# A change to a kernel

A Trainium2 kernel in Tile for eight cores. Each change is traced through the code before it is run; then its result is given, and at the end why.

## The inputs

From the reference program:

~~~python
kernel_name = 'mk_seq_preln_d1_jaxref_r4_5f5f25'
~~~

The reference program's inputs, by name, type and shape, before any split over the cores:

~~~text
L0_attn_x: bfloat16 [4, 512, 512]
L0_attn_W_in: bfloat16 [2048, 512]
L0_attn_conv_w: bfloat16 [1024, 1, 4]
L0_attn_conv_b: bfloat16 [1024]
L0_attn_W_out: bfloat16 [512, 1024]
L0_attn_W_mlp1: bfloat16 [2048, 512]
L0_attn_W_mlp2: bfloat16 [512, 2048]
L0_ffn_gate_w: bfloat16 [16, 512]
L0_ffn_gate_b: bfloat16 [16]
L0_ffn_w1: bfloat16 [16, 352, 512]
L0_ffn_b1: bfloat16 [16, 352]
L0_ffn_w2: bfloat16 [16, 512, 352]
L0_ffn_b2: bfloat16 [16, 512]
L0_ffn_w3: bfloat16 [16, 352, 512]
L0_ffn_b3: bfloat16 [16, 352]
L0_ffn_ws1: bfloat16 [704, 512]
L0_ffn_bs1: bfloat16 [704]
L0_ffn_ws2: bfloat16 [512, 704]
L0_ffn_bs2: bfloat16 [512]
L0_ffn_ws3: bfloat16 [704, 512]
L0_ffn_bs3: bfloat16 [704]
~~~

## The kernel

This version passes the check below.

~~~python
import numpy as np
import concourse.bass as bass
from concourse import mybir
BF = mybir.dt.bfloat16
F32 = mybir.dt.float32
AF = mybir.ActivationFunctionType
ALU = mybir.AluOpType
P = 128
D = 512
T = 256
E = 16
H = 352
HS = 704
EPS = 1e-5
def input_shard_spec():
    return {}
def kernel(tc, ins, outs):
    nc = tc.nc
    x_in = ins["L0_attn_x"][:].rearrange("b t d -> (b t) d")
    w_in = ins["L0_attn_W_in"]
    conv_w = ins["L0_attn_conv_w"]
    conv_b = ins["L0_attn_conv_b"]
    w_out = ins["L0_attn_W_out"]
    w_m1 = ins["L0_attn_W_mlp1"]
    w_m2 = ins["L0_attn_W_mlp2"]
    out = outs[0]
    ident_d = nc.inline_tensor(np.eye(P, dtype=np.float32), name="ident_tab")
    mask_d = nc.inline_tensor(
        np.repeat((np.arange(8) % 2).astype(np.float32)[:, None], 4, axis=1), name="halo_tab"
    )
    pid = nc.scalar.partition_id()
    from contextlib import ExitStack
    with ExitStack() as st:
        const = st.enter_context(tc.sbuf_pool(name="const", bufs=1))
        wa = st.enter_context(tc.sbuf_pool(name="wa", bufs=1))
        we = st.enter_context(tc.sbuf_pool(name="we", bufs=4))
        act = st.enter_context(tc.sbuf_pool(name="act", bufs=1))
        work = st.enter_context(tc.sbuf_pool(name="work", bufs=3))
        ps_acc = st.enter_context(tc.psum_pool(name="ps_acc", bufs=2))
        ps_mm = st.enter_context(tc.psum_pool(name="ps_mm", bufs=4))
        ps_tp = st.enter_context(tc.psum_pool(name="ps_tp", bufs=2))
        xt = act.tile([P, 2, D], BF, name="xt")
        nc.scalar.dma_start(
            out=xt[:], in_=x_in[bass.ds(pid * T, T), :].rearrange("(n p) d -> p n d", p=P)
        )
        xh = act.tile([4, D], BF, name="xh")
        nc.scalar.dma_start(out=xh[:], in_=x_in[bass.ds((pid // 2) * 512 + 252, 4), :])
        hm = const.tile([4, 1], F32, name="hm")
        nc.scalar.dma_start(out=hm[:], in_=mask_d[bass.ds(pid, 1), :].rearrange("o p -> p o"))
        identf = const.tile([P, P], F32, name="identf")
        nc.gpsimd.dma_start(out=identf[:], in_=ident_d[:, :])
        def wtile(name, cols, rows):
            return wa.tile([P, cols, rows], BF, name=name, tag=name)
        wiT = []
        for i in range(4):
            t = wtile(f"wiT{i}", 4, 512)
            nc.sync.dma_start_transpose(out=t[:], in_=w_in[i * 512 : (i + 1) * 512, :])
            wiT.append(t)
        woT = wtile("woT", 8, 512)
        nc.sync.dma_start_transpose(out=woT[:], in_=w_out[:, :])
        m1T = []
        for i in range(2):
            t = wtile(f"m1T{i}", 4, 1024)
            nc.sync.dma_start_transpose(out=t[:], in_=w_m1[i * 1024 : (i + 1) * 1024, :])
            m1T.append(t)
        m2T = []
        for i in range(2):
            t = wtile(f"m2T{i}", 8, 512)
            nc.sync.dma_start_transpose(out=t[:], in_=w_m2[:, i * 1024 : (i + 1) * 1024])
            m2T.append(t)
        s1T = wtile("s1T", 4, HS)
        nc.sync.dma_start_transpose(out=s1T[:], in_=ins["L0_ffn_ws1"][:, :])
        s3T = wtile("s3T", 4, HS)
        nc.sync.dma_start_transpose(out=s3T[:], in_=ins["L0_ffn_ws3"][:, :])
        s2T = wtile("s2T", 6, 512)
        nc.sync.dma_start_transpose(out=s2T[:, 0:5, :], in_=ins["L0_ffn_ws2"][:, 0:640])
        nc.sync.dma_start_transpose(out=s2T[:, 5:6, :], in_=ins["L0_ffn_ws2"][:, 576:704])
        w1f = ins["L0_ffn_w1"][:].rearrange("e h d -> (e h) d")
        w3f = ins["L0_ffn_w3"][:].rearrange("e h d -> (e h) d")
        w2f = ins["L0_ffn_w2"][:].rearrange("e d h -> (e d) h")
        def load_pair(q):
            a = we.tile([P, 4, 2 * H], BF, name="w1T", tag="w1T")
            nc.sync.dma_start_transpose(out=a[:], in_=w1f[q * 2 * H : (q + 1) * 2 * H, :])
            b = we.tile([P, 4, 2 * H], BF, name="w3T", tag="w3T")
            nc.sync.dma_start_transpose(out=b[:], in_=w3f[q * 2 * H : (q + 1) * 2 * H, :])
            c = we.tile([P, 3, 2 * D], BF, name="w2T", tag="w2T")
            nc.sync.dma_start_transpose(out=c[:, 0:2, :], in_=w2f[q * 2 * D : (q + 1) * 2 * D, 0:256])
            nc.sync.dma_start_transpose(out=c[:, 2:3, :], in_=w2f[q * 2 * D : (q + 1) * 2 * D, 224:352])
            nc.gpsimd.memset(c[0:32, 2, :], 0.0)
            return a, b, c
        half = const.tile([P, 3], F32, name="half")
        nc.vector.memset(half[:], 0.5)
        def inv_sqrt(dst, var):
            nc.vector.tensor_scalar_add(dst, var, EPS)
            nc.gpsimd.tensor_tensor(out=dst, in0=dst, in1=half[:, 0 : dst.shape[1]], op=ALU.pow)
            nc.vector.reciprocal(dst, dst)
        def rms_scale(dst, ss):
            nc.gpsimd.tensor_tensor(out=dst, in0=ss, in1=half[:, 0 : dst.shape[1]], op=ALU.pow)
            nc.vector.tensor_scalar_max(dst, dst, 1e-12)
            nc.vector.reciprocal(dst, dst)
        mv = act.tile([P, 3, 2], F32, name="mv")
        nc.vector.memset(mv[:], 1.0)
        st6 = act.tile([P, 3, 6], F32, name="st6")
        rows = const.tile([P, P], BF, name="rows")
        nc.vector.memset(rows[:], 0.0)
        for n in range(2):
            nc.vector.bn_stats(out=st6[:, n, :], in_=xt[:, n, :])
            nc.vector.bn_aggr(out=mv[:, n, :], in_=st6[:, n, :])
        nc.vector.bn_stats(out=st6[0:4, 2, :], in_=xh[:])
        nc.vector.bn_aggr(out=mv[0:4, 2, :], in_=st6[0:4, 2, :])
        r1 = act.tile([P, 3], F32, name="r1")
        inv_sqrt(r1[:], mv[:, :, 1])
        n2 = act.tile([P, 3], F32, name="n2")
        nc.vector.tensor_tensor(out=n2[:], in0=r1[:], in1=r1[:], op=ALU.mult)
        nc.vector.scalar_tensor_tensor(
            out=n2[:], in0=n2[:], scalar=float(D), in1=mv[:, :, 1], op0=ALU.mult, op1=ALU.mult
        )
        sc = act.tile([P, 3], F32, name="sc")
        rms_scale(sc[:], n2[:])
        nc.vector.scalar_tensor_tensor(
            out=sc[:], in0=sc[:], scalar=float(np.sqrt(D)), in1=r1[:], op0=ALU.mult, op1=ALU.mult
        )
        nc.vector.tensor_tensor(out=sc[0:4, 2:3], in0=sc[0:4, 2:3], in1=hm[:], op=ALU.mult)
        ident = const.tile([P, P], BF, name="ident")
        nc.vector.tensor_copy(ident[:], identf[:])
        nc.scalar.dma_start(out=rows[108:116, :], in_=conv_b[:].rearrange("(i p) -> i p", p=P))
        cwb = const.tile([P, 8, 4], BF, name="cwb")
        nc.scalar.dma_start(out=cwb[:], in_=conv_w[:].rearrange("(i p) o k -> p i (o k)", p=P))
        b1, b3 = ins["L0_ffn_b1"], ins["L0_ffn_b3"]
        for bi, b in enumerate((ins["L0_ffn_bs1"], ins["L0_ffn_bs3"])):
            r0 = 96 + bi * 6
            nc.scalar.dma_start(
                out=rows[r0 : r0 + 5, :], in_=b[0:640].rearrange("(i p) -> i p", p=P)
            )
            nc.scalar.dma_start(
                out=rows[r0 + 5 : r0 + 6, :], in_=b[576:704].rearrange("(i p) -> i p", p=P)
            )
        for bi, b in enumerate((b1, b3)):
            for i, o in enumerate((0, 128, 224)):
                nc.gpsimd.dma_start(
                    out=rows[bi * 48 + i * 16 : bi * 48 + i * 16 + 16, :], in_=b[:, o : o + 128]
                )
        gw = const.tile([E, D], BF, name="gw")
        nc.gpsimd.dma_start(out=gw[:], in_=ins["L0_ffn_gate_w"][:, :])
        gbb = const.tile([P, E], BF, name="gbb")
        nc.gpsimd.dma_start(
            out=gbb[:], in_=ins["L0_ffn_gate_b"][:].rearrange("(o e) -> o e", o=1).broadcast_to([P, E])
        )
        b2e = const.tile([E + 1, D], BF, name="b2e")
        nc.gpsimd.dma_start(out=b2e[0:E, :], in_=ins["L0_ffn_b2"][:, :])
        nc.gpsimd.dma_start(
            out=b2e[E : E + 1, :], in_=ins["L0_ffn_bs2"][:].rearrange("(o d) -> o d", o=1)
        )
        nc.gpsimd.memset(s2T[0:64, 5, :], 0.0)
        def transposes(dst, src, kparts=P):
            tp = ps_tp.tile([P, 4, P], BF, name="tp", tag="tp")
            for k in range(4):
                nc.tensor.transpose(
                    tp[:, k, 0:kparts], src[0:kparts, k * P : (k + 1) * P], ident[0:kparts, 0:kparts]
                )
            nc.vector.tensor_copy(dst, tp[:, :, 0:kparts])
        hT = act.tile([P, 4, T + 4], BF, name="hT")
        hh = act.tile([4, D], BF, name="hh")
        nc.vector.tensor_scalar(
            out=hh[:], in0=xh[:], scalar1=mv[0:4, 2, 0:1], scalar2=sc[0:4, 2:3],
            op0=ALU.subtract, op1=ALU.mult,
        )
        transposes(hT[:, :, 0:4], hh, 4)
        for n in range(2):
            h = work.tile([P, D], BF, name="h", tag="h")
            nc.vector.tensor_scalar(
                out=h[:], in0=xt[:, n, :], scalar1=mv[:, n, 0:1], scalar2=sc[:, n : n + 1],
                op0=ALU.subtract, op1=ALU.mult,
            )
            transposes(hT[:, :, 4 + n * P : 4 + (n + 1) * P], h)
        cw = const.tile([P, 8, 4], F32, name="cw")
        nc.vector.tensor_copy(cw[:], cwb[:])
        biasT = const.tile([P, P], F32, name="biasT")
        tpb = ps_tp.tile([P, 4, P], BF, name="tp", tag="tp")
        nc.tensor.transpose(tpb[:, 0, 0:32], rows[96:128, :], ident[96:128, 96:128])
        nc.vector.tensor_copy(biasT[:, 96:128], tpb[:, 0, 0:32])
        y0 = act.tile([P, 2, D], F32, name="y0", tag="ya")
        sx = act.tile([P, 8, T], BF, name="sx", tag="sxg")
        g = act.tile([P, 8, T], BF, name="g")
        for i in range(8):
            pm = ps_mm.tile([P, 512], F32, name="pm", tag="mm")
            wt = wiT[i // 4]
            for k in range(4):
                nc.tensor.matmul(
                    pm[:, 0 : T + 4], wt[:, k, (i % 4) * P : (i % 4 + 1) * P], hT[:, k, :],
                    start=(k == 0), stop=(k == 3),
                )
            xc = work.tile([P, T], F32, name="xc", tag="xc")
            nc.scalar.activation(
                xc[:], pm[:, 4 : T + 4], AF.Identity, bias=biasT[:, 108 + i : 109 + i],
                scale=cw[:, i, 3:4],
            )
            for j in range(3):
                nc.vector.scalar_tensor_tensor(
                    out=xc[:], in0=pm[:, 1 + j : 1 + j + T], scalar=cw[:, i, j : j + 1], in1=xc[:],
                    op0=ALU.mult, op1=ALU.add,
                )
            nc.scalar.activation(sx[:, i, :], xc[:], AF.Silu)
        for n in range(2):
            nc.gpsimd.tensor_scalar(
                out=y0[:, n, :], in0=xt[:, n, :], scalar1=mv[:, n, 0:1], scalar2=r1[:, n : n + 1],
                op0=ALU.subtract, op1=ALU.mult,
            )
        for i in range(0, 8, 2):
            pm = ps_mm.tile([P, 512], F32, name="pm", tag="mm")
            for ii in range(2):
                wt = wiT[2 + (i + ii) // 4]
                c0 = ((i + ii) % 4) * P
                for k in range(4):
                    nc.tensor.matmul(
                        pm[:, ii * T : (ii + 1) * T], wt[:, k, c0 : c0 + P], hT[:, k, 4:],
                        start=(k == 0), stop=(k == 3),
                    )
            sz = work.tile([P, 2, T], BF, name="sz", tag="sz")
            nc.scalar.activation(sz[:].rearrange("p a t -> p (a t)"), pm[:], AF.Silu)
            nc.vector.tensor_tensor(out=g[:, i : i + 2, :], in0=sx[:, i : i + 2, :], in1=sz[:], op=ALU.mult)
        gwT = const.tile([P, 4, E], BF, name="gwT")
        transposes(gwT[:], gw, E)
        tpb = ps_tp.tile([P, 4, P], BF, name="tp", tag="tp")
        nc.tensor.transpose(tpb[:, 0, 0:96], rows[0:96, :], ident[0:96, 0:96])
        nc.vector.tensor_copy(biasT[:, 0:96], tpb[:, 0, 0:96])
        gb = const.tile([P, E], F32, name="gb")
        nc.vector.tensor_copy(gb[:], gbb[:])
        x2 = act.tile([P, 2, D], F32, name="x2")
        ss2 = act.tile([P, 2], F32, name="ss2")
        h2T = act.tile([P, 4, T], BF, name="h2T", tag="xT")
        def wout(n):
            pa = ps_acc.tile([P, 512], F32, name="pa", tag="acc")
            for k in range(8):
                nc.tensor.matmul(
                    pa[:], g[:, k, n * P : (n + 1) * P], woT[:, k, :], start=(k == 0), stop=(k == 7)
                )
            nc.vector.tensor_tensor(out=x2[:, n, :], in0=pa[:], in1=y0[:, n, :], op=ALU.add)
            sq = act.tile([P, D], BF, name="sq", tag="sq")
            nc.scalar.activation(sq[:], x2[:, n, :], AF.Square, accum_out=ss2[:, n : n + 1])
            rms_scale(ss2[:, n : n + 1], ss2[:, n : n + 1])
            h = work.tile([P, D], BF, name="h", tag="h")
            nc.vector.tensor_scalar(
                out=h[:], in0=x2[:, n, :], scalar1=ss2[:, n : n + 1], scalar2=float(np.sqrt(D)),
                op0=ALU.mult, op1=ALU.mult,
            )
            return h
        r = act.tile([P, 16, T], BF, name="r")
        def mlp1(n):
            for i in range(0, 16, 4):
                pm = ps_mm.tile([P, 512], F32, name="pm", tag="mm")
                for ii in range(4):
                    wt = m1T[(i + ii) // 8]
                    c0 = ((i + ii) % 8) * P
                    for k in range(4):
                        nc.tensor.matmul(
                            pm[:, ii * P : (ii + 1) * P], wt[:, k, c0 : c0 + P],
                            h2T[:, k, n * P : (n + 1) * P], start=(k == 0), stop=(k == 3),
                        )
                rv = r[:, i : i + 4, n * P : (n + 1) * P]
                pv = pm[:].rearrange("p (a t) -> p a t", a=4)
                if (i // 4) % 2 == 0:
                    nc.scalar.activation(rv, pv, AF.Relu)
                else:
                    nc.vector.tensor_scalar_max(rv, pv, 0.0)
        h0 = wout(0)
        h1 = wout(1)
        transposes(h2T[:, :, 0:P], h0)
        mlp1(0)
        transposes(h2T[:, :, P:T], h1)
        mlp1(1)
        xo = act.tile([P, 2, D], F32, name="xo")
        xnT = act.tile([P, 4, T], BF, name="xnT", tag="xT")
        xn = act.tile([P, 2, D], BF, name="xn")
        st2 = act.tile([P, 2, 6], F32, name="st2")
        mv2 = act.tile([P, 2, 2], F32, name="mv2")
        r2 = act.tile([P, 2], F32, name="r2")
        for n in range(2):
            nc.vector.tensor_tensor(out=x2[:, n, :], in0=x2[:, n, :], in1=xt[:, n, :], op=ALU.add)
        def mlp2(n):
            pa = ps_acc.tile([P, 512], F32, name="pa", tag="acc")
            for k in range(16):
                nc.tensor.matmul(
                    pa[:], r[:, k, n * P : (n + 1) * P], m2T[k // 8][:, k % 8, :],
                    start=(k == 0), stop=(k == 15),
                )
            nc.vector.tensor_tensor(out=xo[:, n, :], in0=pa[:], in1=x2[:, n, :], op=ALU.add)
            nc.vector.bn_stats(out=st2[:, n, :], in_=xo[:, n, :])
            nc.vector.bn_aggr(out=mv2[:, n, :], in_=st2[:, n, :])
            inv_sqrt(r2[:, n : n + 1], mv2[:, n, 1:2])
            nc.vector.tensor_scalar(
                out=xn[:, n, :], in0=xo[:, n, :], scalar1=mv2[:, n, 0:1], scalar2=r2[:, n : n + 1],
                op0=ALU.subtract, op1=ALU.mult,
            )
        cext = act.tile([P, 2, E + 1], F32, name="cext")
        nc.vector.memset(cext[:], 1.0)
        cbf = act.tile([P, 2, E + 1], BF, name="cbf")
        cT = act.tile([E + 1, T], BF, name="cT")
        def router(n):
            pg = ps_mm.tile([P, 512], F32, name="pm", tag="mm")
            for k in range(4):
                nc.tensor.matmul(
                    pg[:, 0:E], xnT[:, k, n * P : (n + 1) * P], gwT[:, k, :], start=(k == 0), stop=(k == 3)
                )
            nm = work.tile([P, 1], F32, name="nm", tag="nm")
            nc.vector.reduce_max(nm[:], pg[:, 0:E], axis=mybir.AxisListType.X)
            nc.vector.tensor_scalar_mul(nm[:], nm[:], -1.0)
            ex = work.tile([P, E], F32, name="ex", tag="ex")
            sm = work.tile([P, 1], F32, name="sm", tag="sm")
            nc.scalar.activation(ex[:], pg[:, 0:E], AF.Exp, bias=nm[:], accum_out=sm[:])
            nc.vector.reciprocal(sm[:], sm[:])
            nc.vector.tensor_scalar_mul(ex[:], ex[:], sm[:])
            bi = work.tile([P, E], F32, name="bi", tag="bi")
            nc.vector.tensor_tensor(out=bi[:], in0=ex[:], in1=gb[:], op=ALU.add)
            m8 = work.tile([P, 8], F32, name="m8", tag="m8")
            nc.vector.max(m8[:], bi[:])
            nc.vector.scalar_tensor_tensor(
                out=cext[:, n, 0:E], in0=bi[:], scalar=m8[:, 5:6], in1=ex[:], op0=ALU.is_ge, op1=ALU.mult
            )
            nc.vector.tensor_copy(cbf[:, n, :], cext[:, n, :])
        def glu(pm, po, w, bcol1, bcol3, dst):
            s = work.tile([P, T], BF, name="s", tag="s")
            nc.scalar.activation(s[:, 0:w], pm[:, po : po + w], AF.Silu, bias=biasT[:, bcol1 : bcol1 + 1])
            nc.vector.scalar_tensor_tensor(
                out=dst, in0=pm[:, 256 + po : 256 + po + w], scalar=biasT[:, bcol3 : bcol3 + 1],
                in1=s[:, 0:w], op0=ALU.add, op1=ALU.mult,
            )
        gs = act.tile([P, 6, T], BF, name="gs", tag="sxg")
        SOFF = (0, 128, 256, 384, 512, 576)
        def shared1(n):
            for i in range(0, 6, 2):
                pm = ps_mm.tile([P, 512], F32, name="pm", tag="mm")
                for wi, wt in enumerate((s1T, s3T)):
                    for ii in range(2):
                        o = SOFF[i + ii]
                        c0 = wi * 256 + ii * P
                        for k in range(4):
                            nc.tensor.matmul(
                                pm[:, c0 : c0 + P], wt[:, k, o : o + P],
                                xnT[:, k, n * P : (n + 1) * P], start=(k == 0), stop=(k == 3),
                            )
                for ii in range(2):
                    glu(pm, ii * P, P, 96 + i + ii, 102 + i + ii, gs[:, i + ii, n * P : (n + 1) * P])
        mlp2(0)
        mlp2(1)
        transposes(xnT[:, :, 0:P], xn[:, 0, :])
        router(0)
        shared1(0)
        transposes(xnT[:, :, P:T], xn[:, 1, :])
        router(1)
        shared1(1)
        pairs = [load_pair(q) for q in range(E // 2)]
        for n in range(2):
            tp = ps_tp.tile([P, 4, P], BF, name="tp", tag="tp")
            nc.tensor.transpose(tp[0 : E + 1, 0, :], cbf[:, n, :], ident[:])
            nc.vector.tensor_copy(cT[:, n * P : (n + 1) * P], tp[0 : E + 1, 0, :])
        y = act.tile([P, 2, D], F32, name="y", tag="ya")
        yo = act.tile([P, 2, D], BF, name="yo")
        every = [wa.tile([P, 8, D], BF, name=f"every{n}", tag=f"m1T{n}") for n in range(2)]
        for n in range(2):
            pa = ps_acc.tile([P, 512], F32, name="pa", tag="acc")
            for k in range(6):
                nc.tensor.matmul(
                    pa[:], gs[:, k, n * P : (n + 1) * P], s2T[:, k, :], start=(k == 0), stop=False
                )
            nc.tensor.matmul(pa[:], cT[:, n * P : (n + 1) * P], b2e[:], start=False, stop=True)
            nc.vector.tensor_tensor(out=y[:, n, :], in0=pa[:], in1=xo[:, n, :], op=ALU.add)
        def hidden(e):
            w1T, w3T, w2T = pairs[e // 2]
            eo = (e % 2) * H
            ge = work.tile([P, 3, T], BF, name="ge", tag="ge")
            for i, o in enumerate((0, 128, 224)):
                pm = ps_mm.tile([P, 512], F32, name="pm", tag="mm")
                for wi, wt in enumerate((w1T, w3T)):
                    for k in range(4):
                        nc.tensor.matmul(
                            pm[:, wi * T : (wi + 1) * T], wt[:, k, eo + o : eo + o + P], xnT[:, k, :],
                            start=(k == 0), stop=(k == 3),
                        )
                glu(pm, 0, T, i * 16 + e, 48 + i * 16 + e, ge[:, i, :])
            return ge
        def second(e, ge, n):
            w2T = pairs[e // 2][2]
            pa = ps_acc.tile([P, 512], F32, name="pa", tag="acc")
            for k in range(3):
                nc.tensor.matmul(
                    pa[:], ge[:, k, n * P : (n + 1) * P], w2T[:, k, (e % 2) * D : (e % 2 + 1) * D],
                    start=(k == 0), stop=(k == 2),
                )
            dst = yo if e == E - 1 else y
            nc.vector.scalar_tensor_tensor(
                out=dst[:, n, :], in0=pa[:], scalar=cext[:, n, e : e + 1], in1=y[:, n, :],
                op0=ALU.mult, op1=ALU.add,
            )
        for e in range(E - 1):
            ge = hidden(e)
            for n in range(2):
                second(e, ge, n)
        with tc.collective(replica_groups=[list(range(8))], shared_outs=[every[0][:], every[1][:]], sems=2) as cc:
            ge = hidden(E - 1)
            for n in range(2):
                second(E - 1, ge, n)
                cc.remote_dma_broadcast_einops(
                    every[n][:], yo[:, n], remote_sem=cc.sems[n], repeat="R p f -> S p R f"
                )
            for n in range(2):
                cc.wait_inc(cc.sems[n], 16, acquire=[every[n][:]])
        of = out[:].rearrange("b t d -> (b t) d").rearrange("(r n p) d -> p r n d", r=8, p=P)
        for n in range(2):
            (nc.sync if n == 0 else nc.scalar).dma_start(out=of[:, :, n, :], in_=every[n][:])
~~~

## The check

Each version is built for the chip and then run in the instruction-level simulator with its race detector on. The run must end, and the outputs must be finite and agree with the reference within bounds. A version can fail by a data race, a semaphore race, a deadlock, NaN or inf, wrong values, a read of memory that it has not written, or a refusal by the build. The simulator fills memory that was never written with NaN and refuses most reads of bytes that still belong to an earlier tile. Tile gives a tile its slot at its first write; tiles of one tag take their slots in the order in which the code first writes them, while other ready work may be reordered; a deadlock over slots is found when the kernel is built.

## Change 1, to the kernel above

~~~diff
--- before.py
+++ after.py
@@ -1,8 +1,10 @@
+import ml_dtypes
 import numpy as np
 import concourse.bass as bass
 from concourse import mybir
 BF = mybir.dt.bfloat16
 F32 = mybir.dt.float32
+I32 = mybir.dt.int32
 AF = mybir.ActivationFunctionType
 ALU = mybir.AluOpType
 P = 128
@@ -12,6 +14,8 @@
 H = 352
 HS = 704
 EPS = 1e-5
+TABW = 128 + 256 + 32
+SLOTS = 6 * T
 def input_shard_spec():
     return {}
 def kernel(tc, ins, outs):
@@ -24,7 +28,13 @@
     w_m1 = ins["L0_attn_W_mlp1"]
     w_m2 = ins["L0_attn_W_mlp2"]
     out = outs[0]
-    ident_d = nc.inline_tensor(np.eye(P, dtype=np.float32), name="ident_tab")
+    ident_d = nc.inline_tensor(np.eye(P).astype(ml_dtypes.bfloat16), name="ident_tab")
+    tab = np.zeros((P, TABW), np.float32)
+    tab[:, 0:P] = np.triu(np.ones((P, P)))
+    tab[:, P : P + T] = np.arange(1, T + 1)[None, :]
+    tab[0:E, P + T : P + T + E] = np.triu(np.ones((E, E)), 1)
+    tab[0:E, P + T + E :] = np.eye(E)
+    tab_d = nc.inline_tensor(tab.astype(ml_dtypes.bfloat16), name="route_tab")
     mask_d = nc.inline_tensor(
         np.repeat((np.arange(8) % 2).astype(np.float32)[:, None], 4, axis=1), name="halo_tab"
     )
@@ -37,9 +47,9 @@
         act = st.enter_context(tc.sbuf_pool(name="act", bufs=1))
         work = st.enter_context(tc.sbuf_pool(name="work", bufs=3))
         ps_acc = st.enter_context(tc.psum_pool(name="ps_acc", bufs=2))
-        ps_mm = st.enter_context(tc.psum_pool(name="ps_mm", bufs=4))
-        ps_tp = st.enter_context(tc.psum_pool(name="ps_tp", bufs=2))
-        xt = act.tile([P, 2, D], BF, name="xt")
+        ps_mm = st.enter_context(tc.psum_pool(name="ps_mm", bufs=5))
+        ps_tp = st.enter_context(tc.psum_pool(name="ps_tp", bufs=1))
+        xt = act.tile([P, 2, D], BF, name="xt", tag="xt")
         nc.scalar.dma_start(
             out=xt[:], in_=x_in[bass.ds(pid * T, T), :].rearrange("(n p) d -> p n d", p=P)
         )
@@ -47,15 +57,15 @@
         nc.scalar.dma_start(out=xh[:], in_=x_in[bass.ds((pid // 2) * 512 + 252, 4), :])
         hm = const.tile([4, 1], F32, name="hm")
         nc.scalar.dma_start(out=hm[:], in_=mask_d[bass.ds(pid, 1), :].rearrange("o p -> p o"))
-        identf = const.tile([P, P], F32, name="identf")
-        nc.gpsimd.dma_start(out=identf[:], in_=ident_d[:, :])
+        ident = const.tile([P, P], BF, name="ident")
+        nc.gpsimd.dma_start(out=ident[:], in_=ident_d[:, :])
         def wtile(name, cols, rows):
             return wa.tile([P, cols, rows], BF, name=name, tag=name)
-        wiT = []
-        for i in range(4):
+        wiT = [None] * 4
+        for i in (0, 2, 1, 3):
             t = wtile(f"wiT{i}", 4, 512)
             nc.sync.dma_start_transpose(out=t[:], in_=w_in[i * 512 : (i + 1) * 512, :])
-            wiT.append(t)
+            wiT[i] = t
         woT = wtile("woT", 8, 512)
         nc.sync.dma_start_transpose(out=woT[:], in_=w_out[:, :])
         m1T = []
@@ -78,18 +88,25 @@
         w1f = ins["L0_ffn_w1"][:].rearrange("e h d -> (e h) d")
         w3f = ins["L0_ffn_w3"][:].rearrange("e h d -> (e h) d")
         w2f = ins["L0_ffn_w2"][:].rearrange("e d h -> (e d) h")
-        def load_pair(q):
-            a = we.tile([P, 4, 2 * H], BF, name="w1T", tag="w1T")
-            nc.sync.dma_start_transpose(out=a[:], in_=w1f[q * 2 * H : (q + 1) * 2 * H, :])
-            b = we.tile([P, 4, 2 * H], BF, name="w3T", tag="w3T")
-            nc.sync.dma_start_transpose(out=b[:], in_=w3f[q * 2 * H : (q + 1) * 2 * H, :])
-            c = we.tile([P, 3, 2 * D], BF, name="w2T", tag="w2T")
-            nc.sync.dma_start_transpose(out=c[:, 0:2, :], in_=w2f[q * 2 * D : (q + 1) * 2 * D, 0:256])
-            nc.sync.dma_start_transpose(out=c[:, 2:3, :], in_=w2f[q * 2 * D : (q + 1) * 2 * D, 224:352])
-            nc.gpsimd.memset(c[0:32, 2, :], 0.0)
-            return a, b, c
-        half = const.tile([P, 3], F32, name="half")
+        def load_pair(e0, step):
+            w1t = we.tile([P, 4, 2 * H], BF, name=f"w1T{e0}", tag="w1T")
+            w3t = we.tile([P, 4, 2 * H], BF, name=f"w3T{e0}", tag="w3T")
+            w2t = we.tile([P, 3, 2 * D], BF, name=f"w2T{e0}", tag="w2T")
+            for j in range(0, 2, step):
+                for t, wf in ((w1t, w1f), (w3t, w3f)):
+                    nc.sync.dma_start_transpose(
+                        out=t[:, :, j * H : (j + step) * H], in_=wf[(e0 + j) * H : (e0 + j + step) * H, :]
+                    )
+                w2g = w2f[(e0 + j) * D : (e0 + j + step) * D, :]
+                cs = slice(j * D, (j + step) * D)
+                nc.sync.dma_start_transpose(out=w2t[:, 0:2, cs], in_=w2g[:, 0:256])
+                nc.sync.dma_start_transpose(out=w2t[:, 2:3, cs], in_=w2g[:, H - P : H])
+            return [(w1t, w3t, w2t, j) for j in range(2)]
+        half = const.tile([P, 6], F32, name="half")
         nc.vector.memset(half[:], 0.5)
+        warm = const.tile([P, 1], F32, name="warm")
+        nc.gpsimd.tensor_tensor(out=warm[:], in0=half[:, 0:1], in1=half[:, 1:2], op=ALU.pow)
+        nc.scalar.activation(warm[:], half[:, 0:1], AF.Silu)
         def inv_sqrt(dst, var):
             nc.vector.tensor_scalar_add(dst, var, EPS)
             nc.gpsimd.tensor_tensor(out=dst, in0=dst, in1=half[:, 0 : dst.shape[1]], op=ALU.pow)
@@ -109,37 +126,38 @@
         nc.vector.bn_stats(out=st6[0:4, 2, :], in_=xh[:])
         nc.vector.bn_aggr(out=mv[0:4, 2, :], in_=st6[0:4, 2, :])
         r1 = act.tile([P, 3], F32, name="r1")
-        inv_sqrt(r1[:], mv[:, :, 1])
-        n2 = act.tile([P, 3], F32, name="n2")
-        nc.vector.tensor_tensor(out=n2[:], in0=r1[:], in1=r1[:], op=ALU.mult)
-        nc.vector.scalar_tensor_tensor(
-            out=n2[:], in0=n2[:], scalar=float(D), in1=mv[:, :, 1], op0=ALU.mult, op1=ALU.mult
-        )
         sc = act.tile([P, 3], F32, name="sc")
-        rms_scale(sc[:], n2[:])
+        vs = act.tile([P, 2, 3], F32, name="vs")
+        nc.vector.tensor_scalar_add(vs[:, 0, :], mv[:, :, 1], EPS)
+        nc.vector.tensor_scalar_mul(vs[:, 1, :], mv[:, :, 1], float(D))
+        vf = vs[:].rearrange("p a b -> p (a b)")
+        nc.gpsimd.tensor_tensor(out=vf, in0=vf, in1=half[:], op=ALU.pow)
+        nc.vector.reciprocal(r1[:], vs[:, 0, :])
+        nc.vector.tensor_tensor(out=sc[:], in0=vs[:, 1, :], in1=r1[:], op=ALU.mult)
+        nc.vector.tensor_scalar_max(sc[:], sc[:], 1e-12)
+        nc.vector.reciprocal(sc[:], sc[:])
         nc.vector.scalar_tensor_tensor(
             out=sc[:], in0=sc[:], scalar=float(np.sqrt(D)), in1=r1[:], op0=ALU.mult, op1=ALU.mult
         )
         nc.vector.tensor_tensor(out=sc[0:4, 2:3], in0=sc[0:4, 2:3], in1=hm[:], op=ALU.mult)
-        ident = const.tile([P, P], BF, name="ident")
-        nc.vector.tensor_copy(ident[:], identf[:])
-        nc.scalar.dma_start(out=rows[108:116, :], in_=conv_b[:].rearrange("(i p) -> i p", p=P))
+        rows_c = const.tile([8, P], BF, name="rows_c")
+        nc.scalar.dma_start(out=rows_c[:], in_=conv_b[:].rearrange("(i p) -> i p", p=P))
         cwb = const.tile([P, 8, 4], BF, name="cwb")
         nc.scalar.dma_start(out=cwb[:], in_=conv_w[:].rearrange("(i p) o k -> p i (o k)", p=P))
         b1, b3 = ins["L0_ffn_b1"], ins["L0_ffn_b3"]
+        for bi, b in enumerate((b1, b3)):
+            for i, (o, w) in enumerate(((0, 128), (128, 128), (256, 96))):
+                nc.gpsimd.dma_start(
+                    out=rows[bi * 48 + i * 16 : bi * 48 + i * 16 + 16, P - w : P], in_=b[:, o : o + w]
+                )
         for bi, b in enumerate((ins["L0_ffn_bs1"], ins["L0_ffn_bs3"])):
             r0 = 96 + bi * 6
-            nc.scalar.dma_start(
+            nc.gpsimd.dma_start(
                 out=rows[r0 : r0 + 5, :], in_=b[0:640].rearrange("(i p) -> i p", p=P)
             )
-            nc.scalar.dma_start(
+            nc.gpsimd.dma_start(
                 out=rows[r0 + 5 : r0 + 6, :], in_=b[576:704].rearrange("(i p) -> i p", p=P)
             )
-        for bi, b in enumerate((b1, b3)):
-            for i, o in enumerate((0, 128, 224)):
-                nc.gpsimd.dma_start(
-                    out=rows[bi * 48 + i * 16 : bi * 48 + i * 16 + 16, :], in_=b[:, o : o + 128]
-                )
         gw = const.tile([E, D], BF, name="gw")
         nc.gpsimd.dma_start(out=gw[:], in_=ins["L0_ffn_gate_w"][:, :])
         gbb = const.tile([P, E], BF, name="gbb")
@@ -151,7 +169,14 @@
         nc.gpsimd.dma_start(
             out=b2e[E : E + 1, :], in_=ins["L0_ffn_bs2"][:].rearrange("(o d) -> o d", o=1)
         )
-        nc.gpsimd.memset(s2T[0:64, 5, :], 0.0)
+        rt = const.tile([P, TABW], BF, name="rt")
+        nc.gpsimd.dma_start(out=rt[:], in_=tab_d[:, :])
+        tri, iota1, tab16 = rt[:, 0:P], rt[:, P : P + T], rt[0:E, P + T : TABW]
+        keep = const.tile([P, 1], F32, name="keep")
+        nc.vector.memset(keep[:], 1.0)
+        nc.vector.memset(keep[0:32, :], 0.0)
+        ones = const.tile([P, P], BF, name="ones")
+        nc.vector.memset(ones[:], 1.0)
         def transposes(dst, src, kparts=P):
             tp = ps_tp.tile([P, 4, P], BF, name="tp", tag="tp")
             for k in range(4):
@@ -159,7 +184,7 @@
                     tp[:, k, 0:kparts], src[0:kparts, k * P : (k + 1) * P], ident[0:kparts, 0:kparts]
                 )
             nc.vector.tensor_copy(dst, tp[:, :, 0:kparts])
-        hT = act.tile([P, 4, T + 4], BF, name="hT")
+        hT = act.tile([P, 4, T + 4], BF, name="hT", tag="xT")
         hh = act.tile([4, D], BF, name="hh")
         nc.vector.tensor_scalar(
             out=hh[:], in0=xh[:], scalar1=mv[0:4, 2, 0:1], scalar2=sc[0:4, 2:3],
@@ -167,7 +192,7 @@
         )
         transposes(hT[:, :, 0:4], hh, 4)
         for n in range(2):
-            h = work.tile([P, D], BF, name="h", tag="h")
+            h = work.tile([P, D], BF, name="h", tag="a1")
             nc.vector.tensor_scalar(
                 out=h[:], in0=xt[:, n, :], scalar1=mv[:, n, 0:1], scalar2=sc[:, n : n + 1],
                 op0=ALU.subtract, op1=ALU.mult,
@@ -176,13 +201,14 @@
         cw = const.tile([P, 8, 4], F32, name="cw")
         nc.vector.tensor_copy(cw[:], cwb[:])
         biasT = const.tile([P, P], F32, name="biasT")
+        biasC = const.tile([P, 8], F32, name="biasC")
         tpb = ps_tp.tile([P, 4, P], BF, name="tp", tag="tp")
-        nc.tensor.transpose(tpb[:, 0, 0:32], rows[96:128, :], ident[96:128, 96:128])
-        nc.vector.tensor_copy(biasT[:, 96:128], tpb[:, 0, 0:32])
+        nc.tensor.transpose(tpb[:, 0, 0:8], rows_c[:], ident[0:8, 0:8])
+        nc.vector.tensor_copy(biasC[:], tpb[:, 0, 0:8])
         y0 = act.tile([P, 2, D], F32, name="y0", tag="ya")
         sx = act.tile([P, 8, T], BF, name="sx", tag="sxg")
         g = act.tile([P, 8, T], BF, name="g")
-        for i in range(8):
+        def xpart(i):
             pm = ps_mm.tile([P, 512], F32, name="pm", tag="mm")
             wt = wiT[i // 4]
             for k in range(4):
@@ -192,8 +218,7 @@
                 )
             xc = work.tile([P, T], F32, name="xc", tag="xc")
             nc.scalar.activation(
-                xc[:], pm[:, 4 : T + 4], AF.Identity, bias=biasT[:, 108 + i : 109 + i],
-                scale=cw[:, i, 3:4],
+                xc[:], pm[:, 4 : T + 4], AF.Identity, bias=biasC[:, i : i + 1], scale=cw[:, i, 3:4]
             )
             for j in range(3):
                 nc.vector.scalar_tensor_tensor(
@@ -201,12 +226,7 @@
                     op0=ALU.mult, op1=ALU.add,
                 )
             nc.scalar.activation(sx[:, i, :], xc[:], AF.Silu)
-        for n in range(2):
-            nc.gpsimd.tensor_scalar(
-                out=y0[:, n, :], in0=xt[:, n, :], scalar1=mv[:, n, 0:1], scalar2=r1[:, n : n + 1],
-                op0=ALU.subtract, op1=ALU.mult,
-            )
-        for i in range(0, 8, 2):
+        def zpart(i):
             pm = ps_mm.tile([P, 512], F32, name="pm", tag="mm")
             for ii in range(2):
                 wt = wiT[2 + (i + ii) // 4]
@@ -216,14 +236,27 @@
                         pm[:, ii * T : (ii + 1) * T], wt[:, k, c0 : c0 + P], hT[:, k, 4:],
                         start=(k == 0), stop=(k == 3),
                     )
-            sz = work.tile([P, 2, T], BF, name="sz", tag="sz")
+            sz = work.tile([P, 2, T], BF, name="sz", tag="a1")
             nc.scalar.activation(sz[:].rearrange("p a t -> p (a t)"), pm[:], AF.Silu)
             nc.vector.tensor_tensor(out=g[:, i : i + 2, :], in0=sx[:, i : i + 2, :], in1=sz[:], op=ALU.mult)
+        for hf in range(2):
+            for i in range(4):
+                xpart(4 * hf + i)
+            for i in range(0, 4, 2):
+                zpart(4 * hf + i)
+        nb = act.tile([P, 2], F32, name="nb")
+        nc.vector.scalar_tensor_tensor(
+            out=nb[:], in0=mv[:, 0:2, 0], scalar=-1.0, in1=r1[:, 0:2], op0=ALU.mult, op1=ALU.mult
+        )
+        for n in range(2):
+            nc.scalar.activation(
+                y0[:, n, :], xt[:, n, :], AF.Identity, bias=nb[:, n : n + 1], scale=r1[:, n : n + 1]
+            )
         gwT = const.tile([P, 4, E], BF, name="gwT")
         transposes(gwT[:], gw, E)
         tpb = ps_tp.tile([P, 4, P], BF, name="tp", tag="tp")
-        nc.tensor.transpose(tpb[:, 0, 0:96], rows[0:96, :], ident[0:96, 0:96])
-        nc.vector.tensor_copy(biasT[:, 0:96], tpb[:, 0, 0:96])
+        nc.tensor.transpose(tpb[:, 0, :], rows[:], ident[:])
+        nc.vector.tensor_copy(biasT[:], tpb[:, 0, :])
         gb = const.tile([P, E], F32, name="gb")
         nc.vector.tensor_copy(gb[:], gbb[:])
         x2 = act.tile([P, 2, D], F32, name="x2")
@@ -239,7 +272,7 @@
             sq = act.tile([P, D], BF, name="sq", tag="sq")
             nc.scalar.activation(sq[:], x2[:, n, :], AF.Square, accum_out=ss2[:, n : n + 1])
             rms_scale(ss2[:, n : n + 1], ss2[:, n : n + 1])
-            h = work.tile([P, D], BF, name="h", tag="h")
+            h = work.tile([P, D], BF, name="h", tag="a1")
             nc.vector.tensor_scalar(
                 out=h[:], in0=x2[:, n, :], scalar1=ss2[:, n : n + 1], scalar2=float(np.sqrt(D)),
                 op0=ALU.mult, op1=ALU.mult,
@@ -269,7 +302,7 @@
         mlp1(0)
         transposes(h2T[:, :, P:T], h1)
         mlp1(1)
-        xo = act.tile([P, 2, D], F32, name="xo")
+        xo = act.tile([P, 2, D], F32, name="xo", tag="ya")
         xnT = act.tile([P, 4, T], BF, name="xnT", tag="xT")
         xn = act.tile([P, 2, D], BF, name="xn")
         st2 = act.tile([P, 2, 6], F32, name="st2")
@@ -296,28 +329,61 @@
         nc.vector.memset(cext[:], 1.0)
         cbf = act.tile([P, 2, E + 1], BF, name="cbf")
         cT = act.tile([E + 1, T], BF, name="cT")
-        def router(n):
-            pg = ps_mm.tile([P, 512], F32, name="pm", tag="mm")
+        msk = act.tile([P, 2, E], BF, name="msk")
+        q = act.tile([P, 2, E], F32, name="q")
+        cnt = act.tile([E, 1], BF, name="cnt")
+        ni = act.tile([1, 2 * E], I32, name="ni")
+        nf = act.tile([1, 2 * E], F32, name="nf")
+        ex = act.tile([P, 2, E], F32, name="ex")
+        bi = act.tile([P, 2, E], F32, name="bi")
+        m8 = act.tile([P, 2, 8], F32, name="m8")
+        nm = act.tile([P, 2], F32, name="nm")
+        sm = act.tile([P, 2], F32, name="sm")
+        def logits(n):
             for k in range(4):
                 nc.tensor.matmul(
-                    pg[:, 0:E], xnT[:, k, n * P : (n + 1) * P], gwT[:, k, :], start=(k == 0), stop=(k == 3)
-                )
-            nm = work.tile([P, 1], F32, name="nm", tag="nm")
-            nc.vector.reduce_max(nm[:], pg[:, 0:E], axis=mybir.AxisListType.X)
+                    pg[:, n * E : (n + 1) * E], xnT[:, k, n * P : (n + 1) * P], gwT[:, k, :],
+                    start=(k == 0), stop=(k == 3),
+                )
+        def router():
+            pv = pg[:, 0 : 2 * E].rearrange("p (n e) -> p n e", n=2)
+            nc.vector.reduce_max(nm[:], pv, axis=mybir.AxisListType.X)
             nc.vector.tensor_scalar_mul(nm[:], nm[:], -1.0)
-            ex = work.tile([P, E], F32, name="ex", tag="ex")
-            sm = work.tile([P, 1], F32, name="sm", tag="sm")
-            nc.scalar.activation(ex[:], pg[:, 0:E], AF.Exp, bias=nm[:], accum_out=sm[:])
+            for n in range(2):
+                nc.scalar.activation(
+                    ex[:, n, :], pv[:, n, :], AF.Exp, bias=nm[:, n : n + 1], accum_out=sm[:, n : n + 1]
+                )
             nc.vector.reciprocal(sm[:], sm[:])
-            nc.vector.tensor_scalar_mul(ex[:], ex[:], sm[:])
-            bi = work.tile([P, E], F32, name="bi", tag="bi")
-            nc.vector.tensor_tensor(out=bi[:], in0=ex[:], in1=gb[:], op=ALU.add)
-            m8 = work.tile([P, 8], F32, name="m8", tag="m8")
-            nc.vector.max(m8[:], bi[:])
-            nc.vector.scalar_tensor_tensor(
-                out=cext[:, n, 0:E], in0=bi[:], scalar=m8[:, 5:6], in1=ex[:], op0=ALU.is_ge, op1=ALU.mult
-            )
-            nc.vector.tensor_copy(cbf[:, n, :], cext[:, n, :])
+            for n in range(2):
+                nc.vector.scalar_tensor_tensor(
+                    out=bi[:, n, :], in0=ex[:, n, :], scalar=sm[:, n : n + 1], in1=gb[:],
+                    op0=ALU.mult, op1=ALU.add,
+                )
+                nc.vector.max(m8[:, n, :], bi[:, n, :])
+                nc.vector.tensor_scalar(
+                    out=msk[:, n, :], in0=bi[:, n, :], scalar1=m8[:, n, 5:6], scalar2=None, op0=ALU.is_ge
+                )
+            for n in range(2):
+                nc.vector.scalar_tensor_tensor(
+                    out=cext[:, n, 0:E], in0=ex[:, n, :], scalar=sm[:, n : n + 1], in1=msk[:, n, :],
+                    op0=ALU.mult, op1=ALU.mult,
+                )
+            nc.vector.tensor_copy(cbf[:], cext[:])
+        def positions():
+            pq = ps_mm.tile([P, 512], F32, name="pq", tag="mm")
+            nc.tensor.matmul(pq[0:E, 64:65], msk[:, 0, :], ones[:, 0:1], start=True, stop=False)
+            nc.tensor.matmul(pq[0:E, 64:65], msk[:, 1, :], ones[:, 0:1], start=False, stop=True)
+            nc.vector.tensor_copy(cnt[:], pq[0:E, 64:65])
+            nc.tensor.matmul(pq[:, 0:E], tri, msk[:, 0, :], start=True, stop=True)
+            nc.tensor.matmul(pq[:, E : 2 * E], tri, msk[:, 1, :], start=True, stop=False)
+            nc.tensor.matmul(pq[:, E : 2 * E], ones[:], msk[:, 0, :], start=False, stop=True)
+            nc.vector.tensor_tensor(
+                out=q[:], in0=pq[:, 0 : 2 * E].rearrange("p (n e) -> p n e", n=2), in1=msk[:], op=ALU.mult
+            )
+            nc.tensor.matmul(pq[0:1, 128 : 128 + 2 * E], cnt[:], tab16, start=True, stop=True)
+            nc.vector.tensor_scalar_min(nf[0:1, 0:E], pq[0:1, 128 : 128 + E], float(SLOTS))
+            nc.vector.tensor_scalar_max(nf[0:1, E : 2 * E], pq[0:1, 128 + E : 128 + 2 * E], 1.0)
+            nc.vector.tensor_copy(ni[:], nf[:])
         def glu(pm, po, w, bcol1, bcol3, dst):
             s = work.tile([P, T], BF, name="s", tag="s")
             nc.scalar.activation(s[:, 0:w], pm[:, po : po + w], AF.Silu, bias=biasT[:, bcol1 : bcol1 + 1])
@@ -343,63 +409,147 @@
                     glu(pm, ii * P, P, 96 + i + ii, 102 + i + ii, gs[:, i + ii, n * P : (n + 1) * P])
         mlp2(0)
         mlp2(1)
+        pg = ps_mm.tile([P, 512], F32, name="pg", tag="mm")
         transposes(xnT[:, :, 0:P], xn[:, 0, :])
-        router(0)
+        logits(0)
         shared1(0)
         transposes(xnT[:, :, P:T], xn[:, 1, :])
-        router(1)
+        logits(1)
+        router()
         shared1(1)
-        pairs = [load_pair(q) for q in range(E // 2)]
+        experts = []
+        for e0 in range(0, E, 2):
+            experts += load_pair(e0, 1 if e0 == E - 2 else 2)
+        positions()
+        every = [wa.tile([P, 8, D], BF, name=f"every{n}", tag=f"m1T{n}") for n in range(2)]
+        yo = act.tile([P, 2, D], BF, name="yo", tag="xt")
+        ypk = [wa.tile([P, 2, SLOTS + T], BF, name=f"ypk{i}", tag=f"m2T{i}") for i in range(2)]
+        pcw = wa.tile([P, 2, SLOTS + T], BF, name="pcw", tag="woT")
+        acc = [ps_acc.tile([P, 512], F32, name="pa", tag="acc") for n in range(2)]
+        for n in range(2):
+            for k in range(6):
+                r0 = 64 if k == 5 else 0
+                nc.tensor.matmul(
+                    acc[n][:], gs[r0:, k, n * P : (n + 1) * P], s2T[r0:, k, :], start=(k == 0), stop=False
+                )
         for n in range(2):
             tp = ps_tp.tile([P, 4, P], BF, name="tp", tag="tp")
             nc.tensor.transpose(tp[0 : E + 1, 0, :], cbf[:, n, :], ident[:])
             nc.vector.tensor_copy(cT[:, n * P : (n + 1) * P], tp[0 : E + 1, 0, :])
-        y = act.tile([P, 2, D], F32, name="y", tag="ya")
-        yo = act.tile([P, 2, D], BF, name="yo")
-        every = [wa.tile([P, 8, D], BF, name=f"every{n}", tag=f"m1T{n}") for n in range(2)]
-        for n in range(2):
-            pa = ps_acc.tile([P, 512], F32, name="pa", tag="acc")
-            for k in range(6):
-                nc.tensor.matmul(
-                    pa[:], gs[:, k, n * P : (n + 1) * P], s2T[:, k, :], start=(k == 0), stop=False
-                )
-            nc.tensor.matmul(pa[:], cT[:, n * P : (n + 1) * P], b2e[:], start=False, stop=True)
-            nc.vector.tensor_tensor(out=y[:, n, :], in0=pa[:], in1=xo[:, n, :], op=ALU.add)
-        def hidden(e):
-            w1T, w3T, w2T = pairs[e // 2]
-            eo = (e % 2) * H
+            nc.tensor.matmul(acc[n][:], cT[:, n * P : (n + 1) * P], b2e[:], start=False, stop=False)
+        def reg_row(eng, lo, nm_):
+            regs = [eng.alloc_register(f"{nm_}{e}") for e in range(E)]
+            for e in range(0, E, 4):
+                eng.load(regs[e : e + 4], ni[0:1, lo + e : lo + e + 4])
+            return regs
+        nregs = reg_row(nc.tensor, E, "cnt_pe")
+        for e in range(0, E, 4):
+            nc.tensor.move_shape(
+                [nc.tensor.shape_register(e + j) for j in range(4)], [[(1, nregs[e + j])] for j in range(4)]
+            )
+        _, off = nc.values_load_multi_w_load_instructions(
+            ni[0:1, 0:E], engines=(mybir.EngineType.Activation, mybir.EngineType.DVE),
+            min_val=0, max_val=SLOTS,
+            skip_runtime_bounds_check_because="offsets are clamped to [0, SLOTS] where they are computed",
+        )
+        def dyn(ap, e):
+            return ap.shape_from_register(nc.tensor.shape_register(e))
+        def onehot(e):
+            pe = work.tile([P, 2, T], BF, name="pe", tag="a1")
+            for n in range(2):
+                nc.vector.tensor_scalar(
+                    out=pe[:, n, :], in0=iota1, scalar1=q[:, n, e : e + 1], scalar2=None, op0=ALU.is_equal
+                )
+                nc.vector.tensor_scalar(
+                    out=pcw[:, n, bass.ds(off[e], T)], in0=iota1, scalar1=q[:, n, e : e + 1],
+                    scalar2=cext[:, n, e : e + 1], op0=ALU.is_equal, op1=ALU.mult,
+                )
+            return pe
+        def gather(e, pe):
+            xg = work.tile([P, 4, T], BF, name="xg", tag="xg")
+            for kk in range(2):
+                pm = ps_mm.tile([P, 512], F32, name="pm", tag="mm")
+                for k2 in range(2):
+                    k = kk * 2 + k2
+                    for n in range(2):
+                        nc.tensor.matmul(
+                            dyn(pm[:, k2 * T : (k2 + 1) * T], e), xn[:, n, k * P : (k + 1) * P],
+                            dyn(pe[:, n, :], e), start=(n == 0), stop=(n == 1),
+                        )
+                nc.vector.tensor_copy(
+                    xg[:, kk * 2 : kk * 2 + 2, :].rearrange("p a t -> p (a t)"), pm[:]
+                )
+            return xg
+        def hidden(e, xg):
+            w1T, w3T, _, j = experts[e]
             ge = work.tile([P, 3, T], BF, name="ge", tag="ge")
-            for i, o in enumerate((0, 128, 224)):
+            for i, o in enumerate((0, P, H - P)):
+                c1, c3 = i * 16 + e, 48 + i * 16 + e
                 pm = ps_mm.tile([P, 512], F32, name="pm", tag="mm")
                 for wi, wt in enumerate((w1T, w3T)):
                     for k in range(4):
                         nc.tensor.matmul(
-                            pm[:, wi * T : (wi + 1) * T], wt[:, k, eo + o : eo + o + P], xnT[:, k, :],
-                            start=(k == 0), stop=(k == 3),
+                            dyn(pm[:, wi * T : (wi + 1) * T], e), wt[:, k, j * H + o : j * H + o + P],
+                            dyn(xg[:, k, :], e), start=(k == 0), stop=(k == 3),
                         )
-                glu(pm, 0, T, i * 16 + e, 48 + i * 16 + e, ge[:, i, :])
+                s = work.tile([P, T], BF, name="s", tag="s")
+                nc.scalar.activation(
+                    s[:], pm[:, 0:T], AF.Silu, bias=biasT[:, c1 : c1 + 1],
+                    scale=(keep[:] if i == 2 else 1.0),
+                )
+                nc.vector.scalar_tensor_tensor(
+                    out=ge[:, i, :], in0=pm[:, T : 2 * T], scalar=biasT[:, c3 : c3 + 1],
+                    in1=s[:], op0=ALU.add, op1=ALU.mult,
+                )
             return ge
-        def second(e, ge, n):
-            w2T = pairs[e // 2][2]
-            pa = ps_acc.tile([P, 512], F32, name="pa", tag="acc")
-            for k in range(3):
+        def second(e, ge):
+            _, _, w2T, j = experts[e]
+            for kk in range(2):
+                pm = ps_mm.tile([P, 512], F32, name="pm", tag="mm")
+                for k2 in range(2):
+                    c0 = j * D + (kk * 2 + k2) * P
+                    for i in range(3):
+                        nc.tensor.matmul(
+                            dyn(pm[:, k2 * T : (k2 + 1) * T], e), w2T[:, i, c0 : c0 + P],
+                            dyn(ge[:, i, :], e), start=(i == 0), stop=(i == 2),
+                        )
+                nc.scalar.activation(
+                    ypk[kk][:, :, bass.ds(off[e], T)],
+                    pm[:].rearrange("p (a t) -> p a t", a=2), AF.Copy,
+                )
+        def scatter(j, final):
+            tp = ps_tp.tile([P, 6, P], BF, name="tp", tag="tp")
+            sl = slice(j * P, (j + 1) * P)
+            for k in range(4):
+                nc.tensor.transpose(tp[:, k, :], ypk[k // 2][:, k % 2, sl], ident[:])
+            for n in range(2):
+                nc.tensor.transpose(tp[:, 4 + n, :], pcw[:, n, sl], ident[:])
+            so = work.tile([P, 6, P], BF, name="so", tag="so")
+            nc.vector.tensor_copy(so[:], tp[:])
+            for n in range(2):
                 nc.tensor.matmul(
-                    pa[:], ge[:, k, n * P : (n + 1) * P], w2T[:, k, (e % 2) * D : (e % 2 + 1) * D],
-                    start=(k == 0), stop=(k == 2),
-                )
-            dst = yo if e == E - 1 else y
-            nc.vector.scalar_tensor_tensor(
-                out=dst[:, n, :], in0=pa[:], scalar=cext[:, n, e : e + 1], in1=y[:, n, :],
-                op0=ALU.mult, op1=ALU.add,
-            )
-        for e in range(E - 1):
-            ge = hidden(e)
-            for n in range(2):
-                second(e, ge, n)
-        with tc.collective(replica_groups=[list(range(8))], shared_outs=[every[0][:], every[1][:]], sems=2) as cc:
-            ge = hidden(E - 1)
-            for n in range(2):
-                second(E - 1, ge, n)
+                    acc[n][:], so[:, 4 + n, :], so[:, 0:4, :].rearrange("p a t -> p (a t)"),
+                    start=False, stop=final,
+                )
+        pes = [onehot(0), onehot(1)]
+        xgs = [gather(0, pes[0])]
+        tiles_done = 0
+        for e in range(E):
+            if e + 2 < E:
+                pes.append(onehot(e + 2))
+            if e + 1 < E:
+                xgs.append(gather(e + 1, pes[e + 1]))
+            ge = hidden(e, xgs[e])
+            second(e, ge)
+            ready = max(0, SLOTS - T * (E - 1 - e)) // P
+            while tiles_done < ready:
+                scatter(tiles_done, tiles_done == SLOTS // P - 1)
+                tiles_done += 1
+        with tc.collective(
+            replica_groups=[list(range(8))], shared_outs=[every[0][:], every[1][:]], sems=2
+        ) as cc:
+            for n in range(2):
+                nc.vector.tensor_tensor(out=yo[:, n, :], in0=acc[n][:], in1=xo[:, n, :], op=ALU.add)
                 cc.remote_dma_broadcast_einops(
                     every[n][:], yo[:, n], remote_sem=cc.sems[n], repeat="R p f -> S p R f"
                 )
~~~

### Trace

**Step 1. Inventory, in diff order.**
- Imports, `I32`, `TABW` = 416, `SLOTS` = 1536. New tables: bf16 identity and `route_tab`.
- PSUM pools become 2 + 5 + 1. `xt` gets tag `xt`. `ident` is loaded directly. `wiT` loads in order 0, 2, 1, 3.
- `load_pair` fills pair tiles in one or two steps and loses its memset. `half` widens to 6; `warm` is new.
- The statistics use `vs`. `rows_c`/`biasC` hold the conv bias. The expert bias tail loads 96 wide. The `s2T` memset goes; `rt`, `keep`, `ones` arrive.
- `hT` takes tag `xT`; `h`, `sz`, `pe` share `a1`. `xpart`/`zpart` interleave. `y0` moves to ScalarE. `biasT` comes from one transpose. `xo` takes tag `ya`.
- The router is batched through `pg`; `positions` makes `q`, `cnt`, `ni`. `yo` is retagged; `ypk` and `pcw` reuse `m2T*` and `woT`.
- Experts run as onehot, gather, hidden, second and scatter, with register shapes and offsets. The sum stays in `acc` until the collective.

**Step 2. Space.** PSUM is 2 + 5 + 1 = 8 banks. The largest `tp`, [P,6,P] bf16, is 1536 bytes, inside one bank.
SBUF per partition: `wa` = 16384 + 8192 + 16384 + 16384 + 11264 + 6144 = 74752. `we` = 4 × 17408 = 69632. `work` = 3072 + 3072 + 1536 + 4608 + 6144 + 4608 = 23040. `act`, padded to 32 bytes, is 35872; `const` is 4992. The total is 208288 against about 208 KiB. It fits, with about 4,500 bytes spare.

**Step 3. Statistics.** `vs[:,0]` is var + EPS and `vs[:,1]` is D·var; after `pow` 0.5 they are roots. `r1` is the reciprocal of the first and `sc` the product, clamped and inverted. That equals the former sqrt(D·r1²·var). Halo rows 4..127 hold the memset value 1.0. Nothing is unwritten.

**Step 4. Tags with one buffer.** Does `h2T` overwrite a live `hT`? The last read of `hT` is in `zpart`; `transposes(h2T...)` follows `wout`, which needs `g`. `xo` starts in `mlp2`, after `wout` has read `y0`. `yo` is written in the collective, long after `x2 + xt`. `ypk` is 2·1792·2 = 7168 bytes in an 8192-byte slot, after `mlp2`; `pcw` follows the last use of `woT`. No cycle appears.

**Step 5. Rotation of `a1`.** `h0` and `h1` occupy two of three slots. Later `pe0`, `pe1`, `pe2` fill three; `pe3` needs `pe0`, whose reader `gather(0)` was emitted earlier. In a middle trip, e = 7, `pe9` replaces `pe6`, read by `gather(6)` at e = 5. `xg` has at most two live tiles of three. The single `tp` slot is always freed by a copy needing no second `tp`.

**Step 6. Removed zeroing.** The duplicate rows of expert chunk 2 are 224:256, on partitions 0..31. `w2T` there now holds real weights. Are they counted twice? The bias rows load into `P - w : P`, so columns 0..31 stay zero, and `scale=(keep[:] if i == 2 else 1.0)` has zero there. Silu(0·x + 0) = 0, so `ge` is zero given finite PSUM. For `s2T`, `r0 = 64 if k == 5 else 0` uses only channels 640..703, with both operands starting at partition 64.

**Step 7. Routing arithmetic.** `tri[k,p]` is one for k ≤ p, giving inclusive positions 1..; block 1 adds all of block 0 through `ones`. `cnt` ≤ 256 is exact in bf16, and so is the iota. `tab16` columns 0..15 are strictly upper, giving exclusive offsets; columns 16..31 give counts. Six choices times 256 tokens make 1536 barring ties; offsets are clamped to 1536, counts to at least 1.

**Step 8. Shared PSUM banks.** In `pg`, `logits(1)` starts a second group with `start=True` at columns 16..31. By the Trainium skill's PSUM page this clears bits over the bank but no data, and the first group is complete. `pq` groups also finish one after another. Each `acc[n]` has its own bank; its only start is at k = 0, and every later matmul adds over all 512 columns.

**Step 9. Packed coverage.** Expert 0 writes slots 0..255 of `ypk` and `pcw`; its tail is replaced from `off[1]` on. Expert 15 starts at no less than 1280 and reaches at least 1536; its highest end is 1792, the tile's width. At e = 10, `ready` is (1536 − 1280)//128 = 2; five experts remain with at most 1280 slots, so 256 are final. At e = 15, `ready` is 12 and `final` is set on tile 11. Early `onehot` writes land in program order, and no later offset falls below a scattered tile.

**Step 10. Gather and scatter orientation.** `xn` [token, d] against `pe` [token, slot] gives [d, slot], matching `xg[:, k, :]`. `ypk` transposed is [slot, d] and `pcw` transposed is [slot, token], so the product is [token, d]. The bf16 rounding of the weights is of the same order as that of the activations.

**Step 11. Partial writes.** The matmuls write only the count of columns, as in `dyn(pm[:, k2 * T : (k2 + 1) * T], e)`, yet `tensor_copy(..., pm[:])` reads all 512. With a count of 96, columns 96..255 and 352..511 hold earlier contents. Are those NaN? The banks of tag `mm` rotate through `zpart` and `mlp1`, which fill all 512 columns, so the bits are finite. Such columns stay separate through `hidden` and `second`, and land only in tail slots overwritten later or past 1536. The values are harmless. Whether the simulator counts these bytes as the earlier tile's depends on whether ownership follows the operand's static extent or the register extent; the printed lines do not show this. It is the main risk of G.

**Step 12. Registers and engines.** `ni` is written before all loads. Dynamic offsets are used on Activation and DVE, the two engines requested; shape registers on PE. GpSimd touches only SBUF. Each VectorE operation has at most one PSUM tensor. How many shape registers exist, the Trainium skill does not say.

**Step 13. Collective.** Both `yo` writes precede their broadcasts, each with its own semaphore; the waits for 16 are unchanged.

**Step 14. Weighing.** No certain fault was found. The riskiest access is the full-width read of `pm` after a register-sized write. The rotation over fully written banks closes its values, and the `off[e]` overwrites close its effect; ownership stays open. The forecast is a pass, with G as the main alternative.

Verdict before the run: it passes the check (chance of passing: 68 in 100).

### Result

The version read memory that it had not written, or went out of bounds.

~~~text
concourse.bass_interp.WorkerFailure: Worker process crashed during simulation: 1 (exit code 1), 2 (exit code 1), 3 (exit code 1), 4 (exit code 1), 5 (exit code 1), 6 (exit code 1), 7 (exit code 1), 8 (exit code 1)
Worker 1 raised RuntimeError: Attempt to read data for psum tensor pm_1084 (id: 56) accessed memory that's potentially conflicting with
- pm_1026 (line 488, id: 51)
(The other workers' errors are in this exception's `raised`, and on stderr.)
~~~

## Trying a fix

Step 11 found it. `pm_1084` is a PSUM tile read at full width; the columns that its register-sized matmuls skipped still belong to `pm_1026`, the tile allocated at line 488 in `hidden`. A full-width first write must claim each `pm` in `gather`, `hidden` and `second`, leaving every matmul register-sized.

~~~diff
--- before.py
+++ after.py
@@ -470,4 +470,5 @@
             for kk in range(2):
                 pm = ps_mm.tile([P, 512], F32, name="pm", tag="mm")
+                nc.vector.memset(pm[:], 0.0)
                 for k2 in range(2):
                     k = kk * 2 + k2
@@ -487,4 +488,5 @@
                 c1, c3 = i * 16 + e, 48 + i * 16 + e
                 pm = ps_mm.tile([P, 512], F32, name="pm", tag="mm")
+                nc.vector.memset(pm[:], 0.0)
                 for wi, wt in enumerate((w1T, w3T)):
                     for k in range(4):
@@ -507,4 +509,5 @@
             for kk in range(2):
                 pm = ps_mm.tile([P, 512], F32, name="pm", tag="mm")
+                nc.vector.memset(pm[:], 0.0)
                 for k2 in range(2):
                     c0 = j * D + (kk * 2 + k2) * P
~~~

Each `memset` writes all 512 columns before the matmuls, so the tile owns every byte that `tensor_copy`, `activation` or `scalar_tensor_tensor` later reads, and unwritten columns are zero. `start=True` still overwrites the counted columns. No space is added, and slots are claimed in the same order. The remaining risk is a second fault in the register-offset writes to `ypk` and `pcw`, or in the scatter, that this stop hid. Chance of passing: 77 in 100.

The patched version passed the check.

The run confirms that with a full-width `memset` before the matmuls of each `pm`, no read is refused, and that the register-offset writes and the scatter pass too. It was not run on a chip. The patch cures the fault and keeps every register shape. It adds seven VectorE writes per expert, each ahead of the matmuls of its bank. By the code the zeros change no output: they give an owner to bytes whose values never reached it. No run tested the three memsets separately.

## Why change 1 failed

The rule is the check's own: the simulator refuses most reads of bytes that still belong to an earlier tile. Before the change, the matmuls of `hidden` filled all 512 columns of `pm` from operands of fixed width, so each new tile owned whatever its full-width readers took.

By the code only the checker objects. The leftovers are finite after `mlp1` filled every bank, stay in their own columns, and land in tails that a later expert overwrites or past `SLOTS`. No run on a chip is shown.

The trace in hindsight. Step 11 reached the right place and then left it open: "whether ownership follows the operand's static extent or the register extent; the printed lines do not show this". Step 14 then forecast a pass, in effect assuming the static extent.

`move_shape` loads real counts from `nregs`, and a matmul under such a shape writes only those columns. Six choices per token over sixteen experts average 96 of 256 columns, so some experts must write short.

Step 11's rotation argument, that `zpart` and `mlp1` filled the banks, proves finite values only. Those writes belonged to other tiles. The patched version passes with ownership settled by a full-width first write and the register shapes unchanged.

The space sums in Step 2 and the coverage figures in Step 9 hold. No other step named a second fault, and the passing run shows none.

To carry over. When a change can make the written extent of a rotating tile smaller than before, as a register shape does here, compare it with the extent of every reader. Stale values being finite and harmless does not answer the simulator's check on which tile owns the bytes.
